# A change to a kernel

A Trainium2 kernel in raw Bass. Each change is traced through the code before it is run; then its result is given, and at the end why.

## The inputs

From the reference program:

~~~python
kernel_name = 'mk_cond_resid_d4_seqx_r4_e90b1c'
~~~

The reference program's inputs, by name, type and shape:

~~~text
x: float32 [128, 64, 1024]
itok_B_8_3872: int32 [128]
itok_B_0_15: int32 [128]
itok_B_6_15: int32 [128]
itok_B_0_2: int32 [128]
L0_cond_log_dt: float32 [64]
L0_cond_C: float32 [64, 64, 2]
L0_cond_log_A_real: float32 [64, 64]
L0_cond_A_imag: float32 [64, 64]
L0_cond_D: float32 [64]
L1_cond_weights: float32 [16, 64, 64]
L2_cond_base_weight: float32 [1024, 1024]
L2_cond_base_bias: float32 [1024]
L2_cond_lora_A_w: float32 [32, 16, 1024]
L2_cond_lora_B_w: float32 [32, 1024, 16]
L3_cond_W: float32 [1024, 1024]
L3_cond_lora_A: float32 [5, 1024, 32]
L3_cond_lora_B_w: float32 [1024, 32]
~~~

## The kernel

This version passes the check below. Parts that the changes do not touch are left out, as marked.

~~~python
import math
import concourse.bass as bass
from concourse import mybir
F32, F32R = mybir.dt.float32, mybir.dt.float32r
I32, I16, U16 = mybir.dt.int32, mybir.dt.int16, mybir.dt.uint16
ALU = mybir.AluOpType
ACT = mybir.ActivationFunctionType
B, C, T = 128, 64, 1024
N = 64
P = 128
K8 = T // P
S1 = 16
# ... lines 13 to 15 left out
G = 32
HB = T // 2
# ... lines 18 to 34 left out
M1, M2, M5, M4 = range(4)
M6, M7, M3 = range(3)
def program(nc, x, xt_in, steps, cond, adapter, labeler, log_dt, ssm_c, log_a_real, a_imag, ssm_d,
            mix_w, w2, bias2, lora2_a, lora2_b, w3, lora3_a, lora3_b, out):
    base = (nc.sbuf_base + 63) // 64 * 64
    def at(name, shape, dtype, offset):
        size = math.prod(shape[1:]) * mybir.dt.size(dtype)
        assert base + offset + size <= LAYOUT_END, (name, base + offset + size)
        return nc.alloc_sbuf_tensor_at(name, shape, dtype, offset=base + offset), (offset + size + 31) // 32 * 32
    def f(ap):
        return ap.bitcast(F32)
# ... lines 46 to 50 left out
    def plain(i, half, m):
        start = 8 * WIDE + (half * 3 + m) * HB
        return weights[:, i, start:start + HB]
    def quadrant(i, half, m):
        return wide(i, half, m)[:, 0:HB]
    raw_m5, raw_m4, raw_m6, raw_m7 = [], [], [], []
    for i in range(4):
        for raws, start in ((raw_m5, (4 + M5) * WIDE), (raw_m4, (4 + M4) * WIDE),
                            (raw_m6, 8 * WIDE + (3 + M6) * HB), (raw_m7, 8 * WIDE + (3 + M7) * HB)):
            raws.append(at(f"raw{start}_{i}", [P, HB], F32, o_w[i] + 4 * start)[0])
    ident, o = at("ident", [P, P], F32, o_fixed)
    index, o = at("index", [1, 3 * B], I32, o)
    mix, o_mask = at("mix", [P, S1, C], F32, o)
    b3t, _ = at("b3t", [P, T], F32, o)
# ... lines 65 to 77 left out
    b2raw3, o = at("b2raw3", [P, K8, P], F32, o)
# ... lines 79 to 97 left out
    par = nat("par", 4 * 2 * N)
# ... lines 99 to 101 left out
    p2, o = [None] * K8, o_w[1]
    for i in (1, 5):
        p2[i], o = at(f"p2_{i}", [P, K8, P], F32, o)
    o_c = o + AR // P * 4 * T
    for i in (0, 4, 3, 7):
        p2[i], o = at(f"p2_{i}", [P, K8, P], F32, o)
# ... lines 108 to 111 left out
    for i in (2, 6):
        p2[i], o = at(f"p2_{i}", [P, K8, P], F32, o)
    b2raw, o_b2 = at("b2raw", [P, K8, 3 * P], F32, o)
    b2_out, o = at("b2_out", [P, 2, T], F32R, o_b2)
    lora3_out, _ = at("lora3_out", [P, L3N, K8, R3], F32, o_b2)
# ... lines 117 to 124 left out
    kern, _ = at("kern", [G, C, G], F32, o_fac_t)
    assert o <= o_fixed
    p2_late, o = [], o_fac_w
    for i in (3, 7):
        t, o = at(f"p2_late{i}", [P, K8, P], F32, o)
        p2_late.append(t)
# ... lines 131 to 139 left out
    for i in range(2):
        for name, to, shape, dtype in (
                ("ut", ut, [P, 2, K8, P], F32R), ("dt", dt, [P, 2, 2, P], F32R),
                ("toep", toep, [P, 2, TOEP + TFOLD], F32R), ("tri", tri, [P, P], F32)):
            t, o = at(f"{name}{i}", shape, dtype, o)
            to.append(t)
        if i == 0:
            udiff, o = at("udiff", [P, 2, P], F32, o)
            P3_PART = 4
            xt[1], o = at("xt1", [P, K8, P], F32, o)
            lags_first, _ = at("lags_first", [P, T], F32, o)
            yo[0], o = at("yo0", [P, T], F32, o)
            assert o <= o_x + P3_PART * 8 * T
    lags[1], o_lags2 = at("lags1", [P, T], F32, o)
    lags[2], o = at("lags2", [P, T], F32, o_lags2)
    xt[2], o = at("xt2", [P, K8, P], F32, o)
# ... lines 156 to 162 stand in the diff
    o = o_x
    def place(name, shape, dtype=F32):
        nonlocal o
        t, o = at(name, shape, dtype, o)
        return t
    xa11, xs1, xa12, xa22 = (place(n, [P, 2, K4, P], F32R) for n in ("xa11", "xs1", "xa12", "xa22"))
    o_sums = o
    xs2, xs4, xs3 = (place(n, [P, 2, K4, P], F32R) for n in ("xs2", "xs4", "xs3"))
    s2, s4, s3 = (at(n, [P, K4, P], F32, o_sums + 4 * T * i + 2 * T)[0] for i, n in enumerate(("s2", "s4", "s3")))
    a11, a21, a22, a12, s1 = (place(n, [P, K4, P]) for n in ("a11", "a21", "a22", "a12", "s1"))
    def both(name, shape, dtype=F32):
        return [place(f"{name}{v}", shape, dtype) for v in range(2)]
    y_out = both("y_out", [P, T])
    stack = [place("stack0", [P, 2, T], F32R), None]
    tab3, x_nat, x1_in, tab2 = [None] * 2, [None] * 2, [None] * 2, [None] * 2
    stack[1], _ = at("stack1", [P, 2, T], F32R, o_last)
# ... lines 179 to 186 left out
    assert o == o_last
# ... lines 188 to 190 left out
    assert o <= o_rest
    x1_in[0], o = at("x1_in0", [P, T], F32, o_rest)
    m_gath = both("m_gath", [P, P])
    hrow = both("hrow", [P, P])
    x_nat[1], o = at("x_nat1", [P, T], F32, o_rest + 4 * T + 4 * TFOLD)
    tab2[0], o = at("tab2_0", [P, 2, K8, R2], F32, o)
    late_first, _ = at("late_first", [P, 4, HB], U16, o_x + 8 * T)
    psum = nc.alloc_psum_tensor("ps", [P, 4 * T], F32)
    ps = [psum[:, i * T:(i + 1) * T] for i in range(4)]
    kern_d = nc.dram_tensor("kern_d", [C, T + P], F32).ap()
    x1_d = nc.dram_tensor("x1_d", [B, C, T], F32).ap()
    b2_d = nc.dram_tensor("b2_d", [A2N, R2, 2, T], F32).ap()
    c_d = nc.dram_tensor("c_d", [AR + 1, LR], F32).ap()
    b3_d = nc.dram_tensor("b3_d", [R3, 2, T], F32).ap()
    row_d = nc.dram_tensor("row_d", [2, T], F32).ap()
# ... lines 206 to 219 stand in the diff
        return J[name] + 1
    def freed(name):
        return J[name] + 1 if J[name] < J["par"] else J[name]
    SMALL, LATER = 3, 7
    CONSTS = 7 + 12 + 2
    sem = nc.alloc_semaphore
    in_small, in_later, in_b2, in_b2_3, in_a3, in_b3, in_mix = (
        sem(f"in_{n}") for n in ("small", "later", "b2", "b2_3", "a3", "b3", "mix"))
    in_w3 = [sem(f"in_w3_{i}") for i in range(K8)]
    in_w2 = [sem(f"in_w2_{i}") for i in range(K8)]
    in_late = [sem(f"in_late{i}") for i in range(2)]
    consts = sem("consts")
    chain = sem("chain")
    pchain = sem("pchain")
    base_ready = sem("base_ready")
# ... lines 235 to 240 left out
    w3_ready, p2_first, p2_ready = sem("w3_ready"), sem("p2_first"), sem("p2_ready")
    job_done, p3_hi, p3_lo = sem("job_done"), sem("p3_hi"), sem("p3_lo")
    job_free = sem("job_free")
    d_hi, d_raw = sem("d_hi"), sem("d_raw")
    staged_hi, staged_lo = sem("staged_hi"), sem("staged_lo")
# ... lines 246 to 248 left out
    b2_hi, b2_stored = sem("b2_hi"), sem("b2_stored")
# ... lines 250 to 268 left out
    b2_rows = b2_d.rearrange("a r h t -> (a r) h t")
# ... lines 270 to 318 left out
    def products_of(v):
        return ((M1, 0), (M2, 1)) if v == 0 else ((M5, 0), (M4, 1))
    def ids(eng, n, v, base_of):
        limit = A2N if base_of == B else L3N
        return [eng.value_load(index[0:1, bass.ds(4 * n + 2 * v + base_of + b, 1)], min_val=0, max_val=limit - 1) for b in range(2)]
# ... lines 324 to 331 left out
    def load_stack(eng, v, a):
        for b in range(2):
            row = b * (R2 + R3)
            eng.dma_start(f(stack[v][row:row + R2]), b2_d[bass.ds(a[b], 1)].squeeze(0)).then_inc(stack_landed[v], 16)
            eng.dma_start(f(stack[v][KS + row:KS + row + R2, 0]),
                          b2_d[bass.ds(a[b], 1), :, 0, :].squeeze(0)).then_inc(stack_landed[v], 16)
    def h_high(act, n, v):
# ... lines 339 to 341 left out
        for m, part_of in products_of(v):
            for to, of in zip(h_table(0, m), tables(v, part_of)):
                ins = nc.scalar.activation(to, of, ACT.Copy)
# ... lines 345 to 357 left out
    with nc.Block() as block:
        @block.sync
        def _(sp):
            for to, of in ((logs[:, 0:N], log_a_real), (logs[:, N:N + 1], log_dt.unsqueeze(1)), (aim[:], a_imag)):
                sp.dma_start(to, of).then_inc(in_small, 16)
            def load_p2(to, i, landed):
                sp.dma_start(to[:], w2[i]).then_inc(landed, 16)
            for i in range(K8):
                sp.dma_start(w3_raw[:, i], w3[i]).then_inc(in_w3[i], 16)
                if i == 0:
                    load_p2(p2[0], 0, in_w2[0])
                if i == 2:
                    sp.wait_ge(consts, 7)
                    sp.dma_start(kern_d[:, T:T + P], zero[:]).then_inc(kern_stored, 16)
            for i in BLOCKS[1:]:
                load_p2(p2[i], i, in_w2[i])
            sp.dma_start(a3raw[:], lora3_a).then_inc(in_a3, 16)
            sp.dma_start(b2raw[:], lora2_b[:, :, 0:3 * P]).then_inc(in_b2, 16)
# ... lines 376 to 382 stand in the diff
            sp.dma_start(b3t[B3_ROWS], lora3_b).then_inc(in_b3, 16)
            sp.wait_ge(job_free, freed("c"))
            sp.dma_start(c_d[0:AR].rearrange("(m p) n -> p m n", p=P), c_out[:]).then_inc(c_stored, 16)
            sp.dma_start(c_d[AR:AR + 1], c_row[:]).then_inc(c_stored, 16)
            sp.wait_ge(factors, 1)
            for v in range(2):
                load_p2(p2_late[v], (3, 7)[v], in_late[v])
            sp.wait_ge(split_const, 4)
            sp.dma_start(row_d.unsqueeze(0), f(b2_out[0:1])).then_inc(const_stored, 16)
            sp.dma_start(b3_d, f(b2_out[B3_ROWS])).then_inc(const_stored, 16)
            for half in range(2):
                sp.dma_start(mix[C * half:C * half + C], mix_w.rearrange("s c d -> c s d")).then_inc(in_mix, 16)
            sp.wait_ge(kern_ready, 1)
            sp.dma_start(kern_d[:, 0:T].rearrange("h (q r) -> q h r", q=G), kern[:]).then_inc(kern_stored, 16)
# ... lines 397 to 401 left out
                ready(sp, tri_ready, h - BUFS + 1)
                ready(sp, toep_lo, h - BUFS + 1)
                sp.dma_start(lags_of(k, u)[:], toep_view[bass.ds(h, 1), :, :].squeeze(0)).then_inc(lags_in[u % BUFS], 16)
            def store_y(k, u):
                sp.wait_ge(y_front, UNROLL * k + u + 1)
                sp.wait_ge(y_back, UNROLL * k + u + 1)
                sp.dma_start(x1_d[:, bass.ds(UNROLL * k + u, 1), :].squeeze(1), yo[u % 2][:]).then_inc(x1_stored[u % 2], 16)
            sp.wait_ge(kern_stored, 32)
            sp.wait_ge(staged_lo, len(STAGED))
            load_lags(0, 0)
            load_x(0, 0)
            sp.wait_ge(p3_part, 1)
            load_lags(0, 1)
            load_x(0, 1)
# ... lines 416 to 423 stand in the diff
                    load_lags(k + (u + AHEAD) // UNROLL, (u + AHEAD) % UNROLL)
                    load_x(k + (u + AHEAD) // UNROLL, (u + AHEAD) % UNROLL)
                store_y(k, u)
            for u in range(UNROLL):
                channel(0, u)
            with sp.Fori(1, GROUPS - 1) as k:
                for u in range(UNROLL):
                    channel(k, u)
            for u in range(UNROLL - 3):
                channel(GROUPS - 1, u, loads=False)
            sp.wait_ge(c_stored, 32)
            sp.wait_ge(const_stored, 32)
            sp.wait_ge(a3_stored, 16)
            sp.wait_ge(toep_lo, C - 2)
# ... lines 438 to 453 left out
        def _(pool):
# ... lines 455 to 484 left out
            def stage_low(n):
                pool.wait_ge(staged_hi, n + 1)
                tt(staged[n % 2][:, 1], STAGED[n][1][:], f(staged[n % 2][:, 0]), ALU.subtract).then_inc(staged_lo, 1)
            def p2_identity(to, i, landed):
                pool.wait_ge(landed, 16)
                tt(to[:, i, :], to[:, i, :], ident[:], ALU.add).then_inc(p2_ready, 1)
            for i in BLOCKS[1:]:
                p2_identity(p2[i], i, in_w2[i])
                if i == 1:
                    pool.wait_ge(staged_lo, 1)
                    stage_low(1)
            def across(j):
                return part[:, j, :].unsqueeze(2).to_broadcast([P, C, G])
            def steps_of(j):
                return grid[:, j, :].unsqueeze(1).to_broadcast([P, C, G])
            stage_low(2)
            stage_low(3)
            pool.wait_ge(part_ready, 1)
            pool.wait_ge(bias_ready, 1)
            pool.wait_ge(p3_lo, K8)
            tt(fac_v[:], across(1), steps_of(0), ALU.mult).then_inc(fac_turns, 1)
            tt(fac_t[:], across(0), steps_of(0), ALU.mult).then_inc(fac_decay, 1)
            pool.wait_ge(fac_arg, 2)
            tt(fac_v[:], across(1), steps_of(1), ALU.mult).then_inc(fac_turns, 1)
# ... lines 509 to 515 stand in the diff
                        link(tt(mix[rows], mix[rows], ident[rows, C * half:C * half + C].unsqueeze(1).to_broadcast([C, S1, C]),
                                ALU.add))
                    for v in range(2):
                        p2_identity(p2_late[v], (3, 7)[v], in_late[v])
        @block.scalar
        def _(act):
            copy = nc.scalar.activation
            def trig(to, scale, bias):
                nc.scalar.activation(to, to, ACT.Sin, scale=scale, bias=bias).then_inc(fac_sin, 1)
            for to, of in ((cri[:], ssm_c.rearrange("h n c -> h (n c)")), (steps_all[:], steps.unsqueeze(0).to_broadcast([P, B])),
                           (dcol[:], ssm_d.unsqueeze(0).to_broadcast([G, C])),
                           (bias_col[:], bias2),
                           (index[:, 0:B], cond.unsqueeze(0)), (index[:, B:2 * B], adapter.unsqueeze(0)),
                           (index[:, 2 * B:3 * B], labeler.unsqueeze(0))):
                act.dma_start(to, of).then_inc(in_later, 16)
            def stage_high(n):
                name, of = STAGED[n]
                if name == "b2_3":
                    act.wait_ge(in_b2_3, 16)
                elif name[0] == "b":
                    act.wait_ge(in_b2, 16)
# ... lines 537 to 560 stand in the diff
            for i in range(K8):
                act.wait_ge(w3_ready, i + 1)
                copy(p3[:, i, 0, :], w3_raw[:, i], ACT.Copy).then_inc(p3_hi, 1)
                if i == 0:
                    stage_high(0)
            stage_high(1)
            act.wait_ge(trig_in, 1)
            nc.scalar.activation(sin1[:], frac[:], ACT.Sin, scale=TWO_PI).then_inc(trig_out, 1)
            nc.scalar.activation(sinh[:], frac[:], ACT.Sin, scale=TWO_PI / 2).then_inc(trig_out, 1)
            stage_high(2)
            stage_high(3)
            act.wait_ge(kern_stored, 16)
            act.wait_ge(part_ready, 1)
            lower_high(0)
            upper_high(0)
            act.wait_ge(fac_decay, 1)
            nc.scalar.activation(fac_t[:], fac_t[:], ACT.Exp).then_inc(fac_exp, 1)
            stage_high(4)
            act.wait_ge(fac_arg, 1)
            trig(fac_u[:], -TWO_PI, phase[:, 3:4])
            act.wait_ge(fac_arg, 2)
            trig(fac_w[:], -TWO_PI, phase[:, 4:5])
            act.wait_ge(a3_stored, 16)
            b2_high(0, b2_out)
            stage_high(5)
            act.wait_ge(b2_stored, 16)
            b2_high(1, b2_out)
            act.wait_ge(fac_decay, 2)
            nc.scalar.activation(fac_t[:], fac_t[:], ACT.Exp).then_inc(fac_exp, 1)
            act.wait_ge(fac_arg, 3)
            trig(fac_w[:], -TWO_PI, phase[:, 5:6])
# ... lines 592 to 615 stand in the diff
                ready(act, conv_done, h - 1)
                copy(ut[u % 2][:, 0, 0:SPLIT], xt[u % BUFS][:, 0:SPLIT], ACT.Copy).then_inc(ut_hi, 1)
                act.wait_ge(lags_in[u % BUFS], count_in(k, u) + 16)
                copy(toep[u % 2][:, 0, 0:TOEP], lags_of(k, u)[:, :T - TOEP - 1:-1], ACT.Copy)
                act.wait_ge(fold_ready, h + 1)
                copy(toep[u % 2][:, 0, TOEP:], fold[:, ::-1], ACT.Copy).then_inc(toep_hi, 1)
                act.wait_ge(diff_ready, h + 1)
                copy(dt[u % 2][:, 0], udiff[:], ACT.Copy).then_inc(dt_hi, 1)
                copy(tri[u % 2][:], lags_of(k, u)[:, :T - P - 1:-1], ACT.Copy).then_inc(tri_ready, 1)
            def front(k, u):
                h = UNROLL * k + u
                act.wait_ge(half_done, h + 1)
                ready(act, y_back, h)
                copy(shared_in[:], ps[1][:, (u % 2) * HB:(u % 2) * HB + QT], ACT.Copy).then_inc(shared_out, 1)
                ready(act, x1_stored[u % 2], count_in(k, u, 2))
                if isinstance(k, int) and k == u == 0:
                    act.wait_ge(toep_lo, 2)
                    act.wait_ge(tri_ready, 2)
                copy(yo[u % 2][:, 0:HB], ps[2 + u % 2][:, 0:HB], ACT.Copy).then_inc(y_front, 1)
            def channel(k, u, ahead=True):
                if ahead:
                    split_high(k + (u + 1) // UNROLL, (u + 1) % UNROLL)
# ... lines 638 to 647 stand in the diff
            for u in range(UNROLL):
                if u == UNROLL - 1:
                    for v in range(2):
                        h_high(act, 0, v)
                channel(GROUPS - 1, u, ahead=u < UNROLL - 1)
        @block.vector
        def _(dve):
            count = [0]
            def link(ins):
                count[0] += 1
                ins.then_inc(chain, 1)
                dve.wait_ge(chain, count[0])
            tt, ts, stt = nc.vector.tensor_tensor, nc.vector.tensor_scalar, nc.vector.scalar_tensor_tensor
            def w3_identity(i):
                dve.wait_ge(in_w3[i], 16)
# ... lines 663 to 667 left out
            def triangle():
# ... lines 669 to 671 left out
                tt(p2[0][:, 0, :], p2[0][:, 0, :], ident[:], ALU.add).then_inc(p2_first, 1)
# ... lines 673 to 675 left out
                tt(staged[0][:, 1], p2[0][:], f(staged[0][:, 0]), ALU.subtract).then_inc(staged_lo, 1)
# ... lines 677 to 728 left out
            p4 = par[:].rearrange("h (j d n) -> h j d n", j=4, d=2)
# ... lines 730 to 749 left out
                        link(ts(b3t[:], w3_raw[:, c, :], bias_col[:, c:c + 1], None, ALU.mult))
                    else:
                        ins = stt(b3t[:], w3_raw[:, c, :], bias_col[:, c:c + 1], b3t[:], ALU.mult, ALU.add)
                        if c < K8 - 1:
                            link(ins)
                        else:
                            ins.then_inc(bias_ready, 1)
            def reduced(to, of, j):
                link(ts(to, of, phase[:, j:j + 1], ROUND, ALU.add, ALU.add))
                stt(to, to, ROUND, of, ALU.subtract, ALU.subtract).then_inc(fac_arg, 1)
            def lower_low(i):
                t = target(f"d{i}")
                dve.wait_ge(job_done, done(f"d{i}"))
                nc.vector.tensor_copy(raw_m7[i][:], t[:, HB:T]).then_inc(d_raw, 1)
                dve.wait_ge(d_hi, 7 * i + 1)
# ... lines 765 to 782 stand in the diff
                                                      (plain(i, 1, M7), raw_m7[i][:], plain(i, 0, M7)),
                                                      (quadrant(i, 1, M4), raw_m4[i][:], quadrant(i, 0, M4)))):
                    if n not in which:
                        continue
                    dve.wait_ge(d_hi, 7 * i + 4 + n)
                    if n == 3:
                        dve.wait_ge(d_raw, 4 * i + 4)
                    tt(low, raw, f(high), ALU.subtract)
            def b2_low(m, to):
                dve.wait_ge(b2_hi, m + 1)
                tt(to[:, 1], target(f"b2_{m}"), f(to[:, 0]), ALU.subtract).then_inc(job_free, 1)
            dve.wait_ge(w3_ready, K8)
            bias_products(0, 2)
            dve.wait_ge(job_done, done("par"))
            t = target("par")
# ... lines 798 to 801 left out
            upper_low(0)
# ... lines 803 to 810 left out
            dve.wait_ge(staged_lo, 4)
            tt(staged[0][:, 1], STAGED[4][1], f(staged[0][:, 0]), ALU.subtract).then_inc(staged_lo, 1)
            dve.wait_ge(job_done, done("a3a"))
            for h in range(2):
                nc.vector.tensor_copy(lora3_out[:, :, 3 * h:3 * h + 3, :].rearrange("p l c r -> p c l r"),
                                      target("a3a")[:, h * HB:h * HB + 3 * LR].rearrange("p (c l r) -> p c l r", c=3, l=L3N)
                                      ).then_inc(chain if h == 0 else job_free, 1)
            count[0] += 1
            dve.wait_ge(job_done, done("a3b"))
            nc.vector.tensor_copy(lora3_out[:, :, 6:8, :].rearrange("p l c r -> p c l r"),
                                  target("a3b")[:, 0:2 * LR].rearrange("p (c l r) -> p c l r", c=2, l=L3N)).then_inc(job_free, 1)
            dve.wait_ge(fac_sin, 1)
            link(tt(fac_u[:], fac_u[:], across(2), ALU.mult))
            dve.wait_ge(fac_sin, 2)
            link(tt(fac_w[:], fac_w[:], across(3), ALU.mult))
            b2_low(0, b2_out)
            link(tt(fac_u[:], fac_u[:], fac_w[:], ALU.add))
            dve.wait_ge(fac_exp, 1)
            tt(fac_u[:], fac_u[:], fac_t[:], ALU.mult).then_inc(fac_sum, 1)
            dve.wait_ge(fac_sum, 1)
            tt(fac_t[:], across(0), steps_of(1), ALU.mult).then_inc(fac_decay, 1)
            dve.wait_ge(fac_turns, 2)
            reduced(fac_w[:], fac_v[:], 2)
            b2_low(1, b2_out)
            dve.wait_ge(fac_exp, 2)
# ... lines 836 to 841 stand in the diff
            link(nc.vector.tensor_copy(c_out[:, 3], t[:, HB:HB + LR]))
            nc.vector.tensor_copy(c_row[:], t[0:1, HB + LR:HB + 2 * LR]).then_inc(job_free, 1)
            dve.wait_ge(job_done, done("row"))
            nc.vector.tensor_copy(b3t[0:1], target("row")[0:1, :]).then_inc(job_free, 1)
            dve.wait_ge(in_b3, 16)
# ... lines 847 to 860 stand in the diff
            for i in range(2):
                dve.wait_ge(job_done, done(f"k{i}"))
                nc.vector.tensor_copy(kern[:, i * C // 2:(i + 1) * C // 2, :],
                                      target(f"k{i}")[0:G, :].rearrange("q (h r) -> q h r", r=G)).then_inc(job_free, 1)
            dve.wait_ge(job_free, freed("k1"))
# ... lines 866 to 880 stand in the diff
                tt(fold[:], lags_of(k, u)[:, 0:TFOLD], lags_of(k, u)[:, QT:QT + TFOLD], ALU.add).then_inc(fold_ready, 1)
                dve.wait_ge(x_in[u % BUFS], count_in(k, u) + 16)
                ready(dve, dt_lo, UNROLL * k + u)
                raw = xt[u % BUFS]
                tt(udiff[:], raw[:, 0:2], raw[:, 2:4], ALU.subtract).then_inc(diff_ready, 1)
            def split_low(k, u):
                h = UNROLL * k + u
                dve.wait_ge(ut_hi, h + 1)
                tt(ut[u % 2][:, 1, 0:SPLIT], xt[u % BUFS][:, 0:SPLIT], f(ut[u % 2][:, 0, 0:SPLIT]), ALU.subtract).then_inc(ut_lo, 1)
                dve.wait_ge(toep_hi, h + 1)
                tt(toep[u % 2][:, 1, 0:TOEP], lags_of(k, u)[:, :T - TOEP - 1:-1], f(toep[u % 2][:, 0, 0:TOEP]), ALU.subtract)
                dve.wait_ge(fold_ready, h + 1)
                tt(toep[u % 2][:, 1, TOEP:], fold[:, ::-1], f(toep[u % 2][:, 0, TOEP:]), ALU.subtract).then_inc(toep_lo, 1)
                dve.wait_ge(dt_hi, h + 1)
                tt(dt[u % 2][:, 1], udiff[:], f(dt[u % 2][:, 0]), ALU.subtract).then_inc(dt_lo, 1)
            def back(k, u):
                h = UNROLL * k + u
                y, to = ps[2 + u % 2], yo[u % 2]
                dve.wait_ge(conv_done, h + 1)
                dve.wait_ge(y_front, h + 1)
                tt(to[:, HB:HB + QT], y[:, HB:HB + QT], shared_in[:], ALU.add)
                tt(to[:, HB + QT:T], y[:, HB + QT:T], shared_in[:], ALU.subtract).then_inc(y_back, 1)
            def channel(k, u, ahead=2):
                if ahead > 0:
                    split_low(k + (u + 1) // UNROLL, (u + 1) % UNROLL)
                if ahead > 1:
                    sums(k + (u + 2) // UNROLL, (u + 2) % UNROLL)
                back(k, u)
            dve.wait_ge(p3_part, 1)
# ... lines 910 to 920 stand in the diff
            for u in range(UNROLL - 1):
                channel(GROUPS - 1, u, ahead=UNROLL - 1 - u)
            difference(dve, 0)
            dve.wait_ge(conv_done, C - 1)
            for v in range(2):
                for q in range(4):
                    nc.vector.tensor_scalar(late_first[:, 2 * v + q // 2, q % 2 * QT:q % 2 * QT + QT], ramp[:], float(q * QT),
                                            lens_cols[:, v:v + 1], ALU.add, ALU.is_ge).then_inc(masked, 1)
            h_low(dve, 0, 0)
            back(GROUPS - 1, UNROLL - 1)
            h_low(dve, 0, 1)
        @block.tensor
        def _(pe):
            mm = nc.tensor.matmul
            PASSES = ((0, 0), (0, 1), (1, 0))
            def job(name):
                j, to = J[name], ORDER[J[name]][1]
                users = [n for n, t in ORDER[:j] if t == to]
                if users and users[-1] == "par":
                    pe.wait_ge(part_ready, 1)
                elif users:
                    pe.wait_ge(job_free, freed(users[-1]))
                return ps[to]
# ... lines 944 to 947 left out
            stages = [n for n, _ in STAGED]
            def split_job(name):
                n = stages.index(name)
                t = job(name)
                pe.wait_ge(staged_lo, n + 1)
# ... lines 953 to 958 left out
                ins.then_inc(job_done, 1)
# ... lines 960 to 966 left out
            for c in range(K8):
                pe.wait_ge(p3_lo, c + 1)
                pe.wait_ge(staged_lo, 1)
                ins = chunk_of(target("d0"), 0, c)
            ins.then_inc(job_done, 1)
            def parameters():
                t = job("par")
                pe.wait_ge(base_ready, 1)
                pe.wait_ge(in_later, 16 * LATER)
                for q in range(4):
                    ins = nc.tensor.transpose(t[:, HB + q * C:HB + (q + 1) * C], par[:, q * 2 * N:(q + 1) * 2 * N], ident[0:C, 0:C])
                ins.then_inc(job_done, 1)
            split_job("d4")
            pe.wait_ge(p2_first, 1)
            pe.wait_ge(p2_ready, K8 - 1)
            pe.wait_ge(in_a3, 16)
            for name, first, end in (("a3a", 0, 6), ("a3b", 6, 8)):
                t = job(name)
                for i in range(first, end):
                    n = i - first
                    start = n // 3 * HB + n % 3 * LR
                    ins = over_chunks(t[:, start:start + LR], lambda c: p2[i][:, c, :], lambda c: a3raw[:, c, :])
# ... lines 989 to 995 stand in the diff
            for m in range(4):
                start = m // 3 * HB + m % 3 * LR
                over_chunks(t[:, start:start + LR], lambda c: b2raw3[:, c, :] if m == 3 else b2raw[:, c, m * P:(m + 1) * P],
                            lambda c: a3raw[:, c, :])
            over_chunks(t[0:1, HB + LR:HB + 2 * LR], lambda c: bias_col[:, c:c + 1], lambda c: a3raw[:, c, :]).then_inc(job_done, 1)
            t = job("row")
            pe.wait_ge(bias_ready, 1)
            for half in range(2):
                cols = slice(half * HB, (half + 1) * HB)
                ins = mm(t[0:1, cols], ones[:], b3t[:, cols], start=True, stop=True)
            ins.then_inc(job_done, 1)
            for name in ("d1", "d5"):
                split_job(name)
            pe.wait_ge(factors, 1)
            for q in range(2):
                t = job(f"k{q}")
                for h in range(C // 2):
# ... lines 1013 to 1019 stand in the diff
                pe.wait_ge(toep_lo, h + 1)
                pe.wait_ge(dt_lo, h + 1)
                ready(pe, y_front, h - 1)
                y, xs, ds, tp = ps[2 + u % 2], ut[u % 2], dt[u % 2], toep[u % 2]
                shared = ps[1][:, (u % 2) * HB:(u % 2) * HB + QT]
                for i in range(2):
                    for a, b in PASSES:
                        at_col = HB - i * P
                        mm(shared, ds[:, a, i, :], tp[:, b, at_col:at_col + QT],
                           start=i == a == b == 0, stop=i == a == 1)
                pe.wait_ge(ut_lo, h + 1)
                pe.wait_ge(tri_ready, h + 1)
                for half in range(2):
                    if half == 1:
                        ready(pe, y_back, h - 1)
                    for i in range(half_t - 1):
                        for a, b in PASSES:
                            mm(y[:, half * HB + i * P:(half + 1) * HB], xs[:, a, half * half_t + i, :], tp[:, b, 0:HB - i * P],
                               start=i == a == b == 0, stop=False)
                    ins = mm(y[:, (half + 1) * HB - P:(half + 1) * HB], xt[u % BUFS][:, (half + 1) * half_t - 1, :], tri[u % 2][:],
                             start=False, stop=half == 0)
                    if half == 0:
                        ins.then_inc(half_done, 1)
                for i in range(half_t):
                    to = HB if i >= 2 else HB + QT
                    at_col = TOEP + HB - i * P - P
                    for a, b in PASSES:
# ... lines 1047 to 1061 stand in the diff
                for u in range(UNROLL):
                    convolve(k, u)
    with nc.Block() as block:
        @block.sync
        def _(sp):
            def load_x1(n, v):
                sp.dma_start(x1_in[v][:], x1_rows[bass.ds(2 * n + v, 1)].squeeze(0)).then_inc(x1_landed[v], 16)
            def load_x(n, v):
                sp.dma_start(x_nat[v][:], x_rows[bass.ds(2 * n + v, 1)].squeeze(0)).then_inc(x_landed[v], 16)
            def load_c(v, a, l):
                for b in range(2):
                    rows = slice(b * (R2 + R3), b * (R2 + R3) + R2)
                    cols = bass.ds(l[b] * R3, R3)
                    sp.dma_start(c_gath[v][rows, H3], c_adapters[bass.ds(a[b], 1), :, cols].squeeze(0)).then_inc(c_landed[v], 16)
                    sp.dma_start(c_gath[v][KS + b:KS + b + 1, H3], c_d[AR:AR + 1, cols]).then_inc(c_landed[v], 16)
# ... lines 1077 to 1113 left out
        def _(pool):
# ... lines 1115 to 1117 left out
            def gather(n, v):
                for b in range(2):
                    s = pool.value_load(index[0:1, bass.ds(4 * n + 2 * v + b, 1)], min_val=0, max_val=S1 - 1)
# ... lines 1121 to 1139 left out
        def _(act):
            copy = nc.scalar.activation
            def take(n, q, raw, operand=None, bank=MIX_BANK):
                mixing = acc[:, bank, :].rearrange("p (i m) -> p i m", i=K4)
                act.wait_ge(mixed, 4 * n + q + 1)
                ins = copy(raw[:], mixing, ACT.Copy)
                if operand is not None:
                    ins = copy(operand[:, 0], mixing, ACT.Copy)
                ins.then_inc(quarter_read, 1)
            def s1_high(n):
                act.wait_ge(s1_raw, n + 1)
                copy(xs1[:, 0], s1[:], ACT.Copy).then_inc(s1_hi, 1)
# ... lines 1152 to 1158 left out
            def pair(n, last_one):
                act.wait_ge(s_raw, 3 * n + 1)
                copy(xs2[:, 0], s2[:], ACT.Copy).then_inc(s_hi, 1)
                act.wait_ge(s_raw, 3 * n + 2)
                copy(xs4[:, 0], s4[:], ACT.Copy).then_inc(s_hi, 1)
                act.wait_ge(m1_done, n + 1)
                ready(act, y_stored[0], 16 * n)
                copy(halves(y_out[0][:, 0:HB]), of_s, ACT.Copy).then_inc(m1_copied, 1)
                act.wait_ge(s_raw, 3 * n + 3)
                copy(xs3[:, 0], s3[:], ACT.Copy).then_inc(s_hi, 1)
                act.wait_ge(m5_done, n + 1)
                ready(act, y_stored[1], 16 * n)
                copy(halves(y_out[1][:, HB:T]), of_v, ACT.Copy).then_inc(m5_copied, 1)
# ... lines 1172 to 1175 left out
                copy(halves(y_out[0][:, 0:HB]), of_s, ACT.Copy).then_inc(y11_copied, 1)
# ... lines 1177 to 1205 left out
        def _(dve):
# ... lines 1207 to 1324 left out
        def _(pe):
# ... lines 1326 to 1354 left out
            def plain_product(operand, m, bank, chunks, opens):
                for i in chunks:
                    for a, b in PASSES:
                        ins = mm(acc[:, bank], operand[:, a, i, :], plain(i, b, m), start=opens and i == a == b == 0,
# ... lines 1359 to 1374 left out
            def pair(n, last_one):
# ... lines 1376 to 1382 left out
                wide_product(xs1, M5, V_LEFT, V_RIGHT, ALL, True).then_inc(m5_done, 1)
                pe.wait_ge(a12_lo, n + 1)
                pe.wait_ge(m1_copied, n + 1)
                wide_product(xa12, M2, S_LEFT, S_RIGHT, ALL, False).then_inc(m2_done, 1)
                pe.wait_ge(a22_lo, n + 1)
                pe.wait_ge(m5_copied, n + 1)
                wide_product(xa22, M4, V_LEFT, V_RIGHT, FRONT, False)
                turn(n, 0)
                wide_product(xa22, M4, V_LEFT, V_RIGHT, BACK, False).then_inc(m4_done, 1)
# ... lines 1392 to 1396 left out
                plain_product(xs2, M6, P_BANK, FRONT, True)
                turn(n, 1)
                plain_product(xs2, M6, P_BANK, BACK, False).then_inc(m6_done, 1)
# ... lines 1400 to 1409 left out
                plain_product(xs4, M3, Q_BANK, ALL, True)
# ... lines 1411 to 1414 left out
                plain_product(xs3, M7, P_BANK, ALL, False).then_inc(m7_done, 1)
# ... lines 1416 to 1460 left out
~~~

## The check

Each version is built for the chip and then run in the instruction-level simulator with its race detector on. The run must end, and the outputs must be finite and agree with the reference within bounds. A version can fail by a data race, a semaphore race, a deadlock, NaN or inf, wrong values, a read of memory that it has not written, or a refusal by the build. The simulator fills memory that was never written with NaN and refuses most reads of bytes that still belong to an earlier tile. The race detector takes semaphore waits and drains, with what follows from them, as order. Queue order serves between TensorE's matmuls and transposes, except in the row-tile case below; on another engine it does not order a compute instruction's write after an earlier compute instruction's read, whatever the distance. It also counts as data races, when nothing orders them, two engines on one PSUM bank and 32-partition quadrant, reads included; two matmuls from different row tiles of one tiling mode into one bank and quadrant; and two Pool instructions in which different Q7 cores both read or both write the same 16 partitions, the cores being counted from each operand's start partition. A wait on an engine's compute instruction covers its earlier compute instructions. Most reads of SBUF or PSUM bytes last written under another tensor's name are refused, padding included.

## Change 1, to the kernel above

~~~diff
--- before.py
+++ after.py
@@ -156,7 +156,6 @@
     shared_in, o = at("shared_in", [P, QT], F32, o)
     yo[1], o = at("yo1", [P, T], F32, o)
     o_last = o
-    b2_last, _ = at("b2_last", [P, 2, T], F32R, o_last)
     lags[3], o = at("lags3", [P, T], F32, o)
     xt[3], o = at("xt3", [P, K8, P], F32, o)
     assert o <= o_rest
@@ -206,14 +205,14 @@
     a2_d = lora2_a
     a3_d = nc.dram_tensor("a3_d", [L3N, P, K8 * R3], F32).ap()
     ORDER = [
-        ("d0", 0), ("d4", 3), ("par", 1), ("a3a", 2), ("a3b", 1), ("b2_0", 0), ("b2_1", 3), ("b2_2", 2),
-        ("c", 1), ("row", 0), ("d1", 3), ("d5", 2), ("k0", 1), ("k1", 0),
-        ("d2", 3), ("d6", 2), ("d3", 1), ("d7", 2), ("b2_3", 0)]
+        ("d0", 0), ("d4", 3), ("par", 1), ("a3a", 2), ("a3b", 1), ("b2_0", 0), ("b2_1", 3), ("b2_2", 2), ("b2_3", 0),
+        ("c", 1), ("row", 3), ("d1", 2), ("d5", 0), ("k0", 1), ("k1", 3),
+        ("d2", 2), ("d6", 3), ("d3", 1), ("d7", 0)]
     J = {name: j for j, (name, _) in enumerate(ORDER)}
     JOBS = len(ORDER)
     BLOCKS = (0, 4, 1, 5, 2, 6, 3, 7)
     STAGED = [("d0", p2[0]), ("d4", p2[4])] + [(f"b2_{m}", b2raw[:, :, m * P:(m + 1) * P]) for m in range(3)] + [
-        ("d1", p2[1]), ("d5", p2[5]), ("d2", p2[2]), ("d6", p2[6]), ("d3", p2_late[0]), ("d7", p2_late[1]), ("b2_3", b2raw3)]
+        ("b2_3", b2raw3), ("d1", p2[1]), ("d5", p2[5]), ("d2", p2[2]), ("d6", p2[6]), ("d3", p2_late[0]), ("d7", p2_late[1])]
     def target(name):
         return ps[ORDER[J[name]][1]]
     def done(name):
@@ -376,7 +375,7 @@
             sp.dma_start(b2raw3[:], lora2_b[:, :, 3 * P:AR]).then_inc(in_b2_3, 16)
             sp.wait_ge(job_free, freed("a3b"))
             sp.dma_start(a3_d.rearrange("l p n -> p l n"), lora3_out[:].rearrange("p l c r -> p l (c r)")).then_inc(a3_stored, 16)
-            for m in range(3):
+            for m in range(4):
                 sp.wait_ge(job_free, freed(f"b2_{m}"))
                 sp.dma_start(b2_rows[m * P:(m + 1) * P], f(b2_out[:])).then_inc(b2_stored, 16)
             sp.wait_ge(job_done, done("row"))
@@ -416,8 +415,6 @@
             sp.wait_ge(job_done, JOBS)
             load_lags(0, 2)
             load_x(0, 2)
-            sp.wait_ge(job_free, freed("b2_3"))
-            sp.dma_start(b2_rows[3 * P:4 * P], f(b2_last[:])).then_inc(b2_stored, 16)
             sp.wait_ge(b2_stored, 16 * (AR // P))
             def channel(k, u, loads=True):
                 if loads or u < UNROLL - AHEAD:
@@ -509,7 +506,7 @@
             pool.wait_ge(staged_lo, 5)
             for n in range(5, len(STAGED)):
                 stage_low(n)
-                if n == 6:
+                if n == 8:
                     pool.wait_ge(in_mix, 32)
                     for half in range(2):
                         rows = slice(C * half, C * half + C)
@@ -537,24 +534,30 @@
                 elif n == 0:
                     act.wait_ge(p2_first, 1)
                 else:
-                    act.wait_ge(p2_ready, (0, 1, 0, 0, 0, 2, 3, 4, 5, 8, 9)[n])
+                    act.wait_ge(p2_ready, (0, 1, 0, 0, 0, 0, 2, 3, 4, 5, 8, 9)[n])
                 if n >= 2:
                     act.wait_ge(job_done, done(STAGED[n - 2][0]))
                 copy(staged[n % 2][:, 0], of[:], ACT.Copy).then_inc(staged_hi, 1)
             def lower_high(i):
                 act.wait_ge(job_done, done(f"d{i}"))
                 copy(quadrant(i, 0, M1), target(f"d{i}")[:, 0:HB], ACT.Copy).then_inc(d_hi, 1)
-            def upper_high(i):
+            def upper_high(i, which=range(6)):
                 t = target(f"d{i + 4}")
-                act.wait_ge(job_done, done(f"d{i + 4}"))
-                copy(quadrant(i, 0, M2), t[:, 0:HB], ACT.Copy).then_inc(d_hi, 1)
-                act.wait_ge(d_raw, 4 * i + 3)
-                copy(plain(i, 0, M3), t[:, HB:T], ACT.Copy).then_inc(d_hi, 1)
-                copy(quadrant(i, 0, M5), raw_m5[i][:], ACT.Copy).then_inc(d_hi, 1)
-                copy(plain(i, 0, M6), raw_m6[i][:], ACT.Copy).then_inc(d_hi, 1)
-                copy(plain(i, 0, M7), raw_m7[i][:], ACT.Copy).then_inc(d_hi, 1)
-                act.wait_ge(d_raw, 4 * i + 4)
-                copy(quadrant(i, 0, M4), raw_m4[i][:], ACT.Copy).then_inc(d_hi, 1)
+                if 0 in which:
+                    act.wait_ge(job_done, done(f"d{i + 4}"))
+                    copy(quadrant(i, 0, M2), t[:, 0:HB], ACT.Copy).then_inc(d_hi, 1)
+                if 1 in which:
+                    act.wait_ge(d_raw, 4 * i + 3)
+                    copy(plain(i, 0, M3), t[:, HB:T], ACT.Copy).then_inc(d_hi, 1)
+                if 2 in which:
+                    copy(quadrant(i, 0, M5), raw_m5[i][:], ACT.Copy).then_inc(d_hi, 1)
+                if 3 in which:
+                    copy(plain(i, 0, M6), raw_m6[i][:], ACT.Copy).then_inc(d_hi, 1)
+                if 4 in which:
+                    copy(plain(i, 0, M7), raw_m7[i][:], ACT.Copy).then_inc(d_hi, 1)
+                if 5 in which:
+                    act.wait_ge(d_raw, 4 * i + 4)
+                    copy(quadrant(i, 0, M4), raw_m4[i][:], ACT.Copy).then_inc(d_hi, 1)
             def b2_high(m, to):
                 act.wait_ge(job_done, done(f"b2_{m}"))
                 copy(to[:, 0], target(f"b2_{m}"), ACT.Copy).then_inc(b2_hi, 1)
@@ -592,24 +595,25 @@
             act.wait_ge(b2_stored, 32)
             b2_high(2, b2_out)
             stage_high(6)
-            act.wait_ge(staged_lo, 7)
+            act.wait_ge(b2_stored, 48)
+            b2_high(3, b2_out)
+            stage_high(7)
+            act.wait_ge(staged_lo, 8)
             act.wait_ge(c_stored, 32)
             lower_high(1)
-            stage_high(7)
+            stage_high(8)
             upper_high(1)
-            stage_high(8)
-            act.wait_ge(staged_lo, 9)
-            act.wait_ge(b2_stored, 48)
+            stage_high(9)
+            act.wait_ge(staged_lo, 10)
+            act.wait_ge(b2_stored, 64)
             act.wait_ge(const_stored, 32)
             lower_high(2)
-            stage_high(9)
+            stage_high(10)
             upper_high(2)
-            stage_high(10)
-            act.wait_ge(staged_lo, 11)
+            stage_high(11)
+            act.wait_ge(staged_lo, 12)
             act.wait_ge(kern_stored, 32)
             lower_high(3)
-            stage_high(11)
-            upper_high(3)
             def split_high(k, u):
                 h = UNROLL * k + u
                 act.wait_ge(x_in[u % BUFS], count_in(k, u) + 16)
@@ -638,10 +642,10 @@
                 front(k, u)
             act.wait_ge(p3_part, 1)
             split_high(0, 0)
-            b2_high(3, b2_last)
             act.wait_ge(job_done, JOBS)
             for u in range(UNROLL):
                 channel(0, u)
+                upper_high(3, (u - 1,))
             with act.Fori(1, GROUPS - 1) as k:
                 for u in range(UNROLL):
                     channel(k, u)
@@ -765,18 +769,23 @@
                 tt(quadrant(i, 1, M1), t[:, 0:HB], f(quadrant(i, 0, M1)), ALU.subtract)
                 dve.wait_ge(d_raw, 4 * i + 1)
                 tt(raw_m5[i][:], raw_m7[i][:], t[:, 0:HB], ALU.subtract).then_inc(job_free, 1)
-            def upper_low(i):
+            def upper_low(i, which=range(5)):
                 t = target(f"d{i + 4}")
-                dve.wait_ge(job_done, done(f"d{i + 4}"))
-                dve.wait_ge(job_free, freed(f"d{i}"))
-                tt(raw_m6[i][:], t[:, HB:T], raw_m5[i][:], ALU.subtract).then_inc(d_raw, 1)
-                tt(raw_m7[i][:], t[:, HB:T], raw_m7[i][:], ALU.subtract).then_inc(d_raw, 1)
-                dve.wait_ge(d_raw, 4 * i + 3)
-                dve.wait_ge(d_hi, 7 * i + 2)
-                tt(raw_m4[i][:], t[:, 0:HB], raw_m6[i][:], ALU.subtract).then_inc(d_raw, 1)
-                tt(quadrant(i, 1, M2), t[:, 0:HB], f(quadrant(i, 0, M2)), ALU.subtract)
-                dve.wait_ge(d_hi, 7 * i + 3)
-                tt(plain(i, 1, M3), t[:, HB:T], f(plain(i, 0, M3)), ALU.subtract).then_inc(job_free, 1)
+                if 0 in which:
+                    dve.wait_ge(job_done, done(f"d{i + 4}"))
+                    dve.wait_ge(job_free, freed(f"d{i}"))
+                    tt(raw_m6[i][:], t[:, HB:T], raw_m5[i][:], ALU.subtract).then_inc(d_raw, 1)
+                if 1 in which:
+                    tt(raw_m7[i][:], t[:, HB:T], raw_m7[i][:], ALU.subtract).then_inc(d_raw, 1)
+                if 2 in which:
+                    dve.wait_ge(d_raw, 4 * i + 3)
+                    tt(raw_m4[i][:], t[:, 0:HB], raw_m6[i][:], ALU.subtract).then_inc(d_raw, 1)
+                if 3 in which:
+                    dve.wait_ge(d_hi, 7 * i + 2)
+                    tt(quadrant(i, 1, M2), t[:, 0:HB], f(quadrant(i, 0, M2)), ALU.subtract)
+                if 4 in which:
+                    dve.wait_ge(d_hi, 7 * i + 3)
+                    tt(plain(i, 1, M3), t[:, HB:T], f(plain(i, 0, M3)), ALU.subtract).then_inc(job_free, 1)
             def sums_low(i, which=range(4)):
                 for n, (low, raw, high) in enumerate(((quadrant(i, 1, M5), raw_m5[i][:], quadrant(i, 0, M5)),
                                                       (plain(i, 1, M6), raw_m6[i][:], plain(i, 0, M6)),
@@ -836,6 +845,7 @@
             dve.wait_ge(fac_sin, 3)
             tt(fac_v[:], fac_w[:], fac_t[:], ALU.mult).then_inc(factors, 1)
             b2_low(2, b2_out)
+            b2_low(3, b2_out)
             t = target("c")
             dve.wait_ge(job_done, done("c"))
             link(nc.vector.tensor_copy(c_out[:, 0:3], t[:, 0:3 * LR].rearrange("p (m n) -> p m n", m=3)))
@@ -847,14 +857,14 @@
             ts(b3t[B3_ROWS], b3t[B3_ROWS], 0.5, None, ALU.mult).then_inc(b3_scaled, 1)
             dve.wait_ge(b3_scaled, 1)
             dve.wait_ge(job_free, freed("row"))
-            dve.wait_ge(b2_stored, 48)
+            dve.wait_ge(b2_stored, 64)
             for rows in (slice(0, 1), B3_ROWS):
                 nc.vector.tensor_copy(b2_out[rows, 0], b3t[rows]).then_inc(split_const, 1)
             dve.wait_ge(split_const, 2)
             for rows in (slice(0, 1), B3_ROWS):
                 tt(b2_out[rows, 1], b3t[rows], f(b2_out[rows, 0]), ALU.subtract).then_inc(split_const, 1)
             sums_low(0)
-            dve.wait_ge(staged_lo, 7)
+            dve.wait_ge(staged_lo, 8)
             dve.wait_ge(c_stored, 32)
             lower_low(1)
             upper_low(1)
@@ -866,15 +876,14 @@
             link(ts(dcol[:], dcol[:], 1.0, last[:], ALU.add, ALU.mult))
             tt(kern[:, :, G - 1], kern[:, :, G - 1], dcol[:], ALU.add).then_inc(kern_ready, 1)
             sums_low(1)
-            dve.wait_ge(staged_lo, 9)
+            dve.wait_ge(staged_lo, 10)
             dve.wait_ge(const_stored, 32)
             lower_low(2)
             upper_low(2)
             sums_low(2)
-            dve.wait_ge(staged_lo, 11)
+            dve.wait_ge(staged_lo, 12)
             dve.wait_ge(kern_stored, 32)
             lower_low(3)
-            upper_low(3)
             def sums(k, u):
                 dve.wait_ge(lags_in[u % BUFS], count_in(k, u) + 16)
                 ready(dve, toep_lo, UNROLL * k + u)
@@ -910,11 +919,10 @@
             sums(0, 0)
             split_low(0, 0)
             sums(0, 1)
-            b2_low(3, b2_last)
             for u in range(UNROLL):
                 channel(0, u)
-                if 1 <= u <= 4:
-                    sums_low(3, (u - 1,))
+                upper_low(3, ((0,), (1,), (2, 3), (4,), (), (), (), ())[u])
+                sums_low(3, (u - 4,))
             with dve.Fori(1, GROUPS - 1) as k:
                 for u in range(UNROLL):
                     channel(k, u)
@@ -989,7 +997,7 @@
                     if i == 3:
                         parameters()
                 ins.then_inc(job_done, 1)
-            for m in range(3):
+            for m in range(4):
                 split_job(f"b2_{m}")
             t = job("c")
             pe.wait_ge(in_b2_3, 16)
@@ -1013,7 +1021,7 @@
                     c = q * C // 2 + h
                     ins = mm(t[0:G, h * G:(h + 1) * G], fac_u[:, c, :], fac_v[:, c, :], start=True, stop=True)
                 ins.then_inc(job_done, 1)
-            for name in ("d2", "d6", "d3", "d7"):
+            for name in ("d2", "d6", "d3"):
                 split_job(name)
             def convolve(k, u):
                 h = UNROLL * k + u
@@ -1047,15 +1055,15 @@
                         ins = mm(y[:, to:to + QT], xs[:, a, i, :], tp[:, b, at_col:at_col + QT],
                                  start=False, stop=i == half_t - 1 and a == 1)
                 ins.then_inc(conv_done, 1)
-            t = job("b2_3")
-            n = stages.index("b2_3")
+            t = job("d7")
+            n = stages.index("d7")
             pe.wait_ge(staged_lo, n + 1)
             for c in range(K8):
                 ins = chunk_of(t, n, c)
                 if c == P3_PART - 1:
                     ins.then_inc(p3_part, 1)
             ins.then_inc(job_done, 1)
-            pe.wait_ge(job_free, freed("d7"))
+            pe.wait_ge(job_free, freed("d3"))
             for u in range(UNROLL):
                 convolve(0, u)
             with pe.Fori(1, GROUPS) as k:
~~~

### Trace

1. The hunks in order.
- `b2_last` at `o_last` is removed.
- ORDER moves b2_3 to index 8 on ps[0] and gives later jobs new targets; d7 is last, on ps[0].
- STAGED moves b2_3 to n=5.
- SP stores four b2 blocks from `b2_out`; its `b2_last` store and wait go.
- Pool's mix and `p2_late` identity block moves from n==6 to n==8.
- ACT: `p2_ready` tuple extended, `upper_high` split by `which`, `b2_high(3, b2_out)` added, counts raised, `upper_high(3)` moved into the first channel group.
- DVE: `upper_low` split, `b2_low(3, b2_out)` added, counts raised, `upper_low(3)` moved into the first channel group, and `sums_low(3)` shifted there from u=1..4 to u=4..7.
- PE: b2_3 runs with the other b2 jobs, d7 takes the `p3_part` slot, the closing wait becomes `freed("d3")`.

2. New counts. J: d0 0, d4 1, par 2, a3a 3, a3b 4, b2_0 5, b2_1 6, b2_2 7, b2_3 8, c 9, row 10, d1 11, d5 12, k0 13, k1 14, d2 15, d6 16, d3 17, d7 18. `done` is J+1; after par, `freed` is J. DVE increments `job_free` in the order d0, d4, a3a, a3b, b2_0 (5), b2_1, b2_2, b2_3 (8), c (9), row (10), d1 (11), d5 (12), k0, k1 (14), d2 (15), d6, d3 (17), d7 (18). Count and index agree for every name.

3. PSUM reuse through `job`. b2_3 waits for freed(b2_0)=5, row for b2_1, d1 for b2_2, d5 for b2_3, k0 for c, k1 for row, d2 for d1, d6 for k1, d3 for k0, d7 for d5. Each target is freed by an earlier job, so no job waits on a later one. The convolution writes ps[1], ps[2], ps[3] after `pe.wait_ge(job_free, freed("d3"))`=17, which covers d2, d6 and d3. ps[0] holds d7 and `convolve` does not name it. On ps[0], ACT's M2 read signals `d_hi` 23 with DVE's piece 2 reading `t[:, 0:HB]`; that pairing is taken up in step 7.

4. The `b2_out` chain for m=3. ACT waits `b2_stored` 48, then `b2_high(3)` waits done=9. PE needs `staged_lo` 6 (Pool `stage_low(5)` after `stage_high(5)`, which waits `in_b2_3`). DVE `b2_low(3)` waits `b2_hi` 4 and frees; SP waits 8 and stores, giving 64. DVE overwrites `b2_out` only after `dve.wait_ge(b2_stored, 64)`. Each store is held until the previous one has landed, since `b2_high(m)` waits for it, so every wait on 16·m has one meaning. `stage_high(6)` waits done(b2_2) and `p2_ready` 2, `stage_high(7)` waits done(b2_3); both are reachable, and this chain closes.

5. Pool and `p2_ready`. Seven increments come from `BLOCKS[1:]`, the eighth and ninth from `p2_late` after `stage_low(8)`. `stage_high(10)` needs 8 and `stage_high(11)` needs 9. `stage_low(8)` needs `stage_high(8)`, issued after `lower_high(1)`, which needs d1. `in_mix` and `in_late` come from SP after `split_const` 4, which DVE gives before `lower_low(1)`. `lower_high(2)` waits `staged_lo` 10, so Pool must pass the block and run `stage_low(9)`; nothing in the block depends on d2. No cycle here.

6. Overlays of weights and `p2`. `p2[1]`, `p2[5]` begin at `o_w[1]`; `lower_high(1)` waits `staged_lo` 8, covering d1 (n=6) and d5 (n=7). Likewise 10 covers d2, d6 and 12 covers d3, d7. The shifted counts match. `b2raw3` is now read earlier, which only shortens its life. SP's `load_lags(0, 2)` waits `job_done` JOBS, now d7, still the last reader of the staged operand. The sizes behind `o_w` are left out.

7. The interleaved tail on ACT and DVE. `d_hi` is 22 after `lower_high(3)`; `d_raw` is 13 after `lower_low(3)`. UNROLL is left out; the eight-entry tuple points to 8.
- DVE u=0: piece 0, waits done(d7) and freed(d3), reads `t[:, HB:T]`, `d_raw` 14.
- DVE u=1: piece 1, reads `t[:, HB:T]` and `raw_m7[3]`, `d_raw` 15.
- ACT u=1: M2, reads `t[:, 0:HB]`, `d_hi` 23. HB=512 fp32 is one bank, so this is bank 0 and DVE's pieces 0 and 1 are bank 1.
- ACT u=2: waits `d_raw` 15, reads bank 1, `d_hi` 24.
- DVE u=2: piece 2 waits `d_raw` 15 and reads `t[:, 0:HB]`, bank 0; piece 3 then waits `d_hi` 23.

In the passing code `dve.wait_ge(d_hi, 7 * i + 2)` stood before the `raw_m4` instruction. It now stands after it. Does anything order DVE's bank 0 read in piece 2 against ACT's M2 read of bank 0? The Trainium skill, PSUM — Partial Sum Buffer, states that a ScalarE read and a VectorE read on one bank and quadrant collide, and the check counts it.

8. For i=0, 1, 2 the whole `upper_low(i)` runs unsplit, and the moved wait matters there too. DVE: `dve.wait_ge(job_done, done("d4"))`, `dve.wait_ge(job_free, freed("d0"))`, two instructions on bank 1, `dve.wait_ge(d_raw, 3)`, then `tt(raw_m4[i][:], t[:, 0:HB], raw_m6[i][:], ...)`. ACT: `lower_high(0)`, then `upper_high(0)` waits done(d4) and runs `copy(quadrant(i, 0, M2), t[:, 0:HB], ...)`. DVE has waited only on `d_hi` 7i+1, from `lower_low`, which is ACT's M1 copy, earlier than M2. `d_raw` is incremented by DVE alone. ACT's M2 copy waits on no `d_raw` count, so it is not ordered after DVE's read either.

9. The i=0 call sits among left-out lines 798 to 810, so i=1 is traced, where the path is printed. DVE runs `dve.wait_ge(staged_lo, 8)`, `c_stored`, `lower_low(1)`, `upper_low(1)`. `staged_lo` 8 follows `stage_high(7)`, before `lower_high(1)`. `lower_low(1)` waits `d_hi` 8 (M1). done(d5) depends on `staged_lo` 8 and freed(b2_3). ACT's M2 copy (`d_hi` 9) follows `stage_high(8)` and done(d5). No wait of DVE before the `raw_m4[1]` instruction descends from that copy, and ACT waits on nothing that descends from that instruction until `d_raw` 8 in piece 5. Both engines read bank 0 of ps[0], all 128 partitions, with no order between them. The same holds for d6 on ps[3].

10. For i=3 the channel semaphores give an order: DVE's piece 2 follows `back(0, 2)`, which waits `y_front` 3, and ACT's `front(0, 2)` comes after M2 at u=1. `sums_low(3)` at u=4..7 needs `d_hi` 25 to 28, given at ACT u=3..6, and `d_raw` 16 comes at DVE u=2 before ACT u=6. That tail is ordered and ends.

11. Forecast. Counts, PSUM reuse and the `b2_out` chain close, and no cycle was found. The displaced `d_hi` wait leaves ACT's M2 copy and DVE's `raw_m4` instruction unordered on one PSUM bank for i=1 and 2, and probably first for i=0 on ps[3]. The missing order holds on every schedule, so the race detector is expected to report a PSUM bank conflict between two readers.

Verdict before the run: it fails with a data race (chance of passing: 6 in 100).

### Result

The version failed with a data race.

~~~text
PsumBankConflict: PSUM bank conflict (core 0): DVE READ(ps) and the earlier Activation READ(ps) both use PSUM bank 6, partitions 0-31, and nothing orders them: the earlier instruction is Activation instruction #23 and engine DVE is only synchronized with Activation instructions through #22.
Prior Instruction I-834 : ACT Activation wait:S[job_done]>=2 out=[dt.float32r@weights_49_set+608:[[31744, 128], [1, 512]]] in=[dt.float32@ps_set+3072:[[4096, 128], [1, 512]], 0, 1, 0] func=ActivationFunctionType.Copy  update:S[d_hi]++1
Current Instruction I-1554 : DVE TensorTensor wait:S[d_raw]>=3 out=[dt.float32@raw4256_0_51_set:[[512, 128], [1, 512]]] in=[dt.float32@ps_set+3072:[[4096, 128], [1, 512]], dt.float32@raw6400_0_52_set:[[512, 128], [1, 512]]] op=AluOpType.subtract  update:S[d_raw]++1
~~~

## Trying a fix

Step 8 found this fault. In the message i is 0: prior I-834 is the M2 copy after `job_done` 2, current I-1554 the `raw_m4[0]` subtraction after `d_raw` 3, both on bank 6 of `ps[3]`. The `d_hi` wait belongs before it.

~~~diff
--- before.py
+++ after.py
@@ -780,7 +780,7 @@
                 if 2 in which:
                     dve.wait_ge(d_raw, 4 * i + 3)
+                    dve.wait_ge(d_hi, 7 * i + 2)
                     tt(raw_m4[i][:], t[:, 0:HB], raw_m6[i][:], ALU.subtract).then_inc(d_raw, 1)
                 if 3 in which:
-                    dve.wait_ge(d_hi, 7 * i + 2)
                     tt(quadrant(i, 1, M2), t[:, 0:HB], f(quadrant(i, 0, M2)), ALU.subtract)
                 if 4 in which:
~~~

The wait for `d_hi` 7i+2 puts the M2 copy before both bank 0 reads of `upper_low`, for every i. M2 waits on no later `d_raw`, so no cycle arises; for i=3 it is issued at u=1 and awaited at u=2. Piece 3 always follows piece 2 and keeps the order. The remaining risk is a second fault in the reordered jobs or in overlays whose lines are left out. Chance of passing: 88 in 100.

The patched version passed the check.

The pass confirms that the moved wait closes the race for the unsplit calls with i from 0 to 2, and that the reordered jobs end with right values; the patched version was not run on a chip. It cures the fault and restores the order of the passing kernel. It gives up only the overlap of the two colliding reads. For i=3 step 10 already found an order.

## Why change 1 failed

The rule is the check's: two engines on one PSUM bank and quadrant need an order, reads included. Before the change, `dve.wait_ge(d_hi, 7 * i + 2)` stood ahead of the `raw_m4` instruction and supplied it.

A chip would be exposed too: the Trainium skill, PSUM — Partial Sum Buffer, reports that overlapping ScalarE and VectorE reads of one bank and quadrant raise a collision error and mostly return wrong data. Whether these two overlap on a chip: not run.

The trace in hindsight. Steps 7 and 8 decided it: they found the displaced wait and showed that `d_raw` and `d_hi` 7i+1 leave the two reads unordered. The message settles step 11's "probably first for i=0 on ps[3]". The pairs for d5 and d6 in step 9 were not reported by the failing run; the patched version covers them too.

Step 5 is false in saying that `in_late` comes from SP after `split_const` 4: SP issues the two `p2_late` loads after `sp.wait_ge(factors, 1)` and before `sp.wait_ge(split_const, 4)`; of the two, only the `in_mix` loads follow that wait. The error does not touch the verdict.

Steps 6 (`o_w` sizes) and 7 (UNROLL guessed as 8) rested on left-out lines; the patched version passed with both as they are.

To carry over. When a routine that reads PSUM is cut into pieces, compare the position of each wait with the original: a wait placed ahead of an instruction that does not use the other engine's output may be there to keep two engines' reads of one bank apart.
